# A change to a kernel

A Trainium2 kernel in raw Bass. Each change is traced through the code before it is run; then its result is given, and at the end why.

## The inputs

From the reference program:

~~~python
kernel_name = 'mk_hybrid_d2_jaxref_r8_174a96'
~~~

The reference program's inputs, by name, type and shape:

~~~text
L0_attn_a_x: float32 [2, 1024, 128]
L0_attn_a_Wq: float32 [1024, 128]
L0_attn_a_Wk: float32 [256, 128]
L0_attn_a_Wv: float32 [256, 128]
L0_attn_a_Wo: float32 [128, 1024]
L0_attn_a_qA: float32 [8, 128]
L0_attn_a_qB: float32 [1024, 8]
L0_attn_a_kA: float32 [8, 128]
L0_attn_a_kB: float32 [256, 8]
L0_attn_a_vA: float32 [8, 128]
L0_attn_a_vB: float32 [256, 8]
L0_attn_a_oA: float32 [8, 1024]
L0_attn_a_oB: float32 [128, 8]
L0_attn_b_Wq: float32 [128, 128]
L0_attn_b_bq: float32 [128]
L0_attn_b_Wk: float32 [128, 128]
L0_attn_b_bk: float32 [128]
L0_attn_b_Wv: float32 [128, 128]
L0_attn_b_bv: float32 [128]
L0_attn_b_Wo: float32 [128, 128]
L0_attn_b_bo: float32 [128]
L0_ffn_gate_query: float32 [16, 128]
L0_ffn_log_temp: float32 []
L0_ffn_w1: float32 [16, 128, 512]
L0_ffn_b1: float32 [16, 512]
L0_ffn_w2: float32 [16, 512, 128]
L0_ffn_b2: float32 [16, 128]
L1_attn_a_Wq: float32 [128, 128]
L1_attn_a_Wk: float32 [128, 128]
L1_attn_a_Wv: float32 [128, 128]
L1_attn_a_Wo: float32 [128, 128]
L1_attn_b_time_decay: float32 [128]
L1_attn_b_time_first: float32 [128]
L1_attn_b_time_mix_k: float32 [1, 1, 128]
L1_attn_b_time_mix_v: float32 [1, 1, 128]
L1_attn_b_time_mix_r: float32 [1, 1, 128]
L1_attn_b_W_key: float32 [128, 128]
L1_attn_b_W_value: float32 [128, 128]
L1_attn_b_W_receptance: float32 [128, 128]
L1_attn_b_W_output: float32 [128, 128]
L1_ffn_ln1_w: float32 [128]
L1_ffn_c_attn_w: float32 [128, 384]
L1_ffn_c_proj_w: float32 [128, 128]
L1_ffn_ln2_w: float32 [128]
L1_ffn_router_w: float32 [128, 8]
L1_ffn_w1: float32 [128, 2048]
L1_ffn_w2: float32 [2048, 128]
~~~

## The kernel

This version passes the check below. Parts that the changes do not touch are left out, as marked.

~~~python
from contextlib import ExitStack, contextmanager
import concourse.bass as bass
from concourse import mybir
import numpy as np
F32 = mybir.dt.float32
U32 = mybir.dt.uint32
BF16 = mybir.dt.bfloat16
F32R = mybir.dt.float32r
ALU = mybir.AluOpType
ACT = mybir.ActivationFunctionType
AX = mybir.AxisListType.X
P = 128
B, T = 2, 1024
NT = T // P
TT = B * NT
N = B * T
HALF = 512
MASKED = -1.0e30
NQ, NKV, HD, RANK = 16, 4, 64, 8
REP = NQ // NKV
LORA_SCALE = 16 / RANK
NH, HD8 = 16, 8
L0B_SCALE = 1.0 / np.sqrt(HD8 * 2.0) / 1.5
E0, DFF0, CAP, SINK = 16, 512, 32, 6
POOL_SLOTS = 3
LN_SERIES = 0.01
E1, F1, TOPK = 8, 256, 2
# ... lines 28 to 34 stand in the diff
        if self.names[name] > 1:
            name = f"{name}_{self.names[name]}"
        return self.ctx.enter_context(self.nc.sbuf_tensor(name, shape, dt))
@contextmanager
def phase(S, n_sems):
    sems = S.pool[:n_sems]
    with S.nc.Block() as block:
        yield block, sems
    nums = [s.num for s in sems]
    S.nc.multi_engine_barrier(list(S.nc.engines), sems_to_clear=range(min(nums), max(nums) + 1))
class Chain:
    def __init__(self, eng, sem):
        self.eng, self.sem, self.n = eng, sem, 0
# ... lines 48 to 51 left out
    def wait(self):
        self.eng.wait_ge(self.sem, self.n)
    def link(self, ins):
        self.mark(ins)
        self.wait()
def load(S, pairs):
    with phase(S, 1) as (block, (landed,)):
        @block.sync
        def _(sp):
            for dst, src in pairs:
                sp.dma_start(dst, src).then_inc(landed, 16)
            sp.wait_ge(landed, 16 * len(pairs))
def layer_norm(S, src, wcol=None):
# ... lines 65 to 90 left out
        def _(act):
            act.wait_ge(var_ready, 1)
            act.activation(S.rstd[:], S.rstd[:], ACT.Sqrt).then_inc(std_ready, 1)
            for g in range(TT // 4):
                act.wait_ge(tp_ready, g + 1)
                act.activation(S.XTf[:, g * HALF:(g + 1) * HALF], S.PS[:, g % 2, :], ACT.Copy,
                               scale=1.0 if wcol is None else wcol).then_inc(tp_read, 1)
class Unit:
    def __init__(self, chains, dst, bias=None, add_scale=None, rows=P, func=None, scale=None,
                 row_bias=None):
        self.chains, self.dst, self.bias, self.add_scale, self.rows = chains, dst, bias, add_scale, rows
        self.func, self.scale, self.row_bias = func, scale, row_bias
def products(S, units):
    on_dve = [u.add_scale is not None or u.row_bias is not None or (n % 2 == 0 and u.func is None) for n, u in enumerate(units)]
    before = [sum(on_dve[:n + 1]) for n in range(len(units))]
    def used(u):
        return max(sl.stop for sl, _ in u.chains)
    with phase(S, 3) as (block, (bank_ready, dve_read, act_read)):
# ... lines 109 to 121 left out
        def _(dve):
            for n, u in enumerate(units):
# ... lines 124 to 126 left out
                bank = S.PS[0:u.rows, n % 4, 0:used(u)]
                if u.add_scale is not None:
                    dve.scalar_tensor_tensor(u.dst, bank, u.add_scale, u.dst, ALU.mult, ALU.add).then_inc(dve_read, 1)
                elif u.row_bias is not None:
                    dve.tensor_tensor(u.dst.rearrange("p (t c) -> p t c", c=P), bank.rearrange("p (t c) -> p t c", c=P),
                                      u.row_bias.unsqueeze(1).to_broadcast([P, HALF // P, P]), ALU.add).then_inc(dve_read, 1)
                elif u.scale is not None:
                    dve.tensor_scalar(u.dst, bank, u.scale, None, ALU.mult).then_inc(dve_read, 1)
                elif u.bias is not None:
                    dve.tensor_scalar(u.dst, bank, u.bias, None, ALU.add).then_inc(dve_read, 1)
                else:
                    dve.tensor_copy(u.dst, bank).then_inc(dve_read, 1)
        @block.scalar
        def _(act):
            for n, u in enumerate(units):
# ... lines 142 to 144 left out
                bank = S.PS[0:u.rows, n % 4, 0:used(u)]
                act.activation(u.dst, bank, u.func or (ACT.Identity if u.bias is not None else ACT.Copy),
                               bias=u.bias if u.bias is not None else 0.0,
                               scale=u.scale if u.scale is not None else 1.0).then_inc(act_read, 1)
def channel_units(S, w, dst, src=None, bias=None, func=None, scale=None):
    src = S.XTf if src is None else src
    return [Unit([(slice(0, HALF), [(w, src[:, n * HALF:(n + 1) * HALF])])], dst[:, n * HALF:(n + 1) * HALF],
                 bias=bias, func=func, scale=scale) for n in range(N // HALF)]
def token_units(S, w, dst, src=None, add_scale=None, bias=None):
    src = S.XTf if src is None else src
    units = []
    for g in range(TT // 4):
        chains = [(slice(k * P, (k + 1) * P), [(src[:, (4 * g + k) * P:(4 * g + k + 1) * P], w)]) for k in range(4)]
        units.append(Unit(chains, dst[:, 4 * g:4 * g + 4, :].rearrange("p t c -> p (t c)"), add_scale=add_scale,
                          row_bias=bias))
    return units
def units_of(nk):
    out = []
    for side in range(2):
        js = range(4 * side, 4 * side + 4)
        for kt in range(nk(js[-1])):
            out.append((side, kt, P * next(n for n, j in enumerate(js) if nk(j) > kt)))
    return out
# ... lines 168 to 291 stand in the diff
            def scores(e):
# ... lines 293 to 428 stand in the diff
                        t0 = NT * b + 4 * side
# ... lines 430 to 472 stand in the diff
        def _(pe):
            for g in range(TT // 4):
                for k in range(4):
                    m = pe.transpose(S.PS[:, g, k * P:(k + 1) * P], AO[:, 4 * g + k, :], S.ident[:])
                m.then_inc(turned, 1)
        @block.vector
        def _(dve):
            for g in range(0, TT // 4, 2):
                dve.wait_ge(turned, g + 1)
                dve.tensor_copy(OT[:, g * HALF:(g + 1) * HALF], S.PS[:, g, :]).then_inc(dve_read, 1)
        @block.scalar
        def _(act):
            for g in range(1, TT // 4, 2):
                act.wait_ge(turned, g + 1)
                act.activation(OT[:, g * HALF:(g + 1) * HALF], S.PS[:, g, :], ACT.Copy).then_inc(act_read, 1)
def narrow_attention(S, Q, K, V, nk, tri, use_max):
# ... lines 489 to 504 stand in the diff
def split_b(t):
    return t.rearrange("p (b t) -> p b t", b=B)
RING = 18
def wide_heads(S, Kh, Kl, V, OT):
    PS, total = S.PS, B * REP * NT
    late = 2
    def item(s):
        ps, k = divmod(s, NT)
        return 2 * (ps // 2) + k % 2, 4 * (ps % 2) + k // 2
    with phase(S, 10) as (block, (rows_ready, max_done, exp_done, inv_done, normed, turned, act_copied, dve_copied, pv_done, o_read)):
        def scores(s):
            return PS[:, 2 * (s % 2):2 * (s % 2) + 2, :].rearrange("p a c -> p (a c)")
        @block.tensor
        def _(pe):
            for s in range(total + NT + late + 1):
                if s < total:
                    hh, j = item(s)
                    q, b = S.Qw[:, hh, j * P:(j + 1) * P], hh // REP
                    if s >= 2:
                        pe.wait_ge(exp_done, s - 1)
                    for c0 in (0, HALF):
# ... lines 526 to 529 left out
                if 0 <= t < total:
                    ps, kt = divmod(t, NT)
# ... lines 532 to 541 left out
                if 0 <= v < total:
                    ps, kt = divmod(v, NT)
# ... lines 544 to 592 left out
        def _(pool):
            for s in range(total):
                pool.wait_ge(inv_done, s + 1)
                pool.tensor_scalar(S.Pr[:, s % RING, :], S.Pr[:, s % RING, :], S.rinv4[:, s % 4:s % 4 + 1], None,
                                   ALU.mult).then_inc(normed, 1)
def attention_l0a(S, D):
    with ExitStack() as ctx:
        outer, S.ctx = S.ctx, ctx
        V = S.sb("l0a_v", [P, B, NT, HD])
        Kh, Kl = S.sb("l0a_kh", [P, B, T], F32R), S.sb("l0a_kl", [P, B, T], F32R)
        S.Qw = S.sb("l0a_qw", [P, B * REP, T], F32R)
        S.nmax4, S.rsum4, S.rinv4 = (S.sb(f"l0a_{x}", [P, 4]) for x in ("nmax", "rsum", "rinv"))
# ... lines 605 to 610 left out
        with S.nc.Fori(0, NKV) as g:
# ... lines 612 to 618 left out
            with ExitStack() as S.ctx:
                t_cos, t_sin = S.sb("l0a_tc", [P, 2, HALF]), S.sb("l0a_ts", [P, 2, HALF])
                t_sum, t_hi = S.sb("l0a_sum", [P, 2, HALF]), S.sb("l0a_hi", [P, 2, HALF], F32R)
                jobs = []
                for b in range(B):
                    heads = [(slice(HD * (h % 2), HD * (h % 2 + 1)), S.Qw[0:HD, REP * b + h, :], S.Qw[HD:P, REP * b + h, :])
# ... lines 625 to 646 left out
        S.ctx = outer
def rope_project(S, x, jobs, cosT, sinT, t_cos, t_sin, t_sum, t_hi):
    units = [(job, n) for job in jobs for n in range(T // HALF)]
    with phase(S, 6) as (block, (bank_ready, bank_read, summed, hi_done, lo_done, copied)):
        @block.tensor
        def _(pe):
            for u, ((b, w, ws, scale, targets), n) in enumerate(units):
                if u >= 2:
                    pe.wait_ge(bank_read, 2 * (u - 1))
                xn = x[:, b, n * HALF:(n + 1) * HALF]
                pe.matmul(S.PS[:, 2 * (u % 2), :], w, xn, start=True, stop=True)
                pe.matmul(S.PS[:, 2 * (u % 2) + 1, :], ws, xn, start=True, stop=True).then_inc(bank_ready, 1)
# ... lines 659 to 680 left out
        def _(pool):
            for u, ((b, w, ws, scale, targets), n) in enumerate(units):
                pool.wait_ge(bank_read, 2 * (u + 1))
                if u >= 2:
                    pool.wait_ge(lo_done, u - 1)
                    pool.wait_ge(copied, u - 1)
                pool.tensor_tensor(t_sum[:, u % 2, :], t_cos[:, u % 2, :], t_sin[:, u % 2, :], ALU.add).then_inc(summed, 1)
        @block.scalar
        def _(act):
            for u, ((b, w, ws, scale, targets), n) in enumerate(units):
                act.wait_ge(summed, u + 1)
                act.activation(t_hi[:, u % 2, :], t_sum[:, u % 2, :], ACT.Copy, scale=scale).then_inc(hi_done, 1)
                for ch, hi, lo in targets:
                    ins = act.activation(hi[:, n * HALF:(n + 1) * HALF], t_sum[ch, u % 2, :], ACT.Copy, scale=scale)
                ins.then_inc(copied, 1)
def moe_l0(S, D):
    with ExitStack() as ctx:
        outer, S.ctx = S.ctx, ctx
        tA, dA = S.sb("snk_t", [P, NT, B * E0]), S.sb("snk_d", [P, NT, B * E0])
        R = B * E0
# ... lines 701 to 719 left out
        PS = S.PS
        with phase(S, 9) as (block, (lg, dve_done, to_act, from_act, tp, bc, spread, columns, landed)):
# ... lines 722 to 779 left out
            def _(dve):
# ... lines 781 to 789 left out
                def wide(x):
# ... lines 791 to 890 left out
            def _(pool):
                for s in range(NS - POOL_SLOTS, NS):
                    pool.tensor_scalar(OHT[:, s, :], S.iota[:], idxc[:, s:s + 1], gc[:, s:s + 1],
                                       ALU.is_equal, ALU.mult)
# ... lines 895 to 904 left out
        units = []
# ... lines 906 to 913 left out
        S.ctx = outer
def attention_l0b(S, D):
    with ExitStack() as ctx:
        outer, S.ctx = S.ctx, ctx
        Q, K, V = (S.sb(f"l0b_{x}", [P, N]) for x in "qkv")
        w, bias = S.w["L0_attn_b"], S.b_rows
        with ExitStack() as S.ctx:
# ... lines 921 to 924 left out
            chunks = [(QKt[:, i, NT * b:NT * (b + 1), :], (Q, K)[i][:, b * T:(b + 1) * T]) for i in range(2) for b in range(B)]
            with phase(S, 9) as (block, (squared, summed, rooted, inverse, done, divided, turned, copied, halved)):
# ... lines 927 to 938 left out
                def _(dve):
                    ch = Chain(dve, done)
                    def total(c):
# ... lines 942 to 945 left out
                    for c, (x, out) in enumerate(chunks):
# ... lines 947 to 951 left out
                        heads = x.rearrange("p t (h e) -> p t h e", e=HD8)
# ... lines 953 to 965 left out
                def _(pool):
                    pool.tensor_scalar(half_bo[:], bias[:, 3, :], 0.5, None, ALU.mult).then_inc(halved, 1)
                    pool.wait_ge(halved, 1)
                    pool.tensor_tensor(S.X[:], S.X[:], half_bo[:].unsqueeze(1).to_broadcast([P, TT, P]), ALU.add)
        S.ctx = ctx
        OT = narrow_attention(S, Q, K, V, lambda j: j + 1, "diag", False)
        products(S, token_units(S, w["o"], S.X, src=OT, add_scale=0.5))
        S.ctx = outer
def attention_l1a(S, D):
    with ExitStack() as ctx:
        outer, S.ctx = S.ctx, ctx
        Q, K, V = (S.sb(f"l1a_{x}", [P, N]) for x in "qkv")
# ... lines 978 to 982 left out
        S.ctx = outer
def block_l1(S, D):
    with ExitStack() as ctx:
        outer, S.ctx = S.ctx, ctx
# ... lines 987 to 989 left out
            def _(dve):
                dve.tensor_copy(Y[:], S.XN[:]).then_inc(copied, 1)
        layer_norm(S, Y, wcol=S.ln1[:])
# ... lines 993 to 1000 left out
        S.ctx = ctx
        layer_norm(S, Y, wcol=S.ln2[:])
# ... lines 1003 to 1005 left out
            def _(dve):
                dve.tensor_tensor(S.X[:], S.X[:], Y[:], ALU.add).then_inc(added, 1)
        S.ctx = outer
def moe_l1(S, D, Y):
# ... lines 1010 to 1015 left out
    PS = S.PS
# ... lines 1017 to 1021 left out
        def _(sp):
            load_pair(sp, 0, 0, first)
            sp.wait_ge(first, 32)
        psr = PS[:, 0, 0:TT * E1].rearrange("p (t e) -> p t e", e=E1)
        @block.tensor
        def _(pe):
            for t in range(TT):
                m = pe.matmul(psr[:, t, :], S.XTf[:, t * P:(t + 1) * P], S.w["router"], start=True, stop=True)
            m.then_inc(routed, 1)
        @block.scalar
        def _(act):
            act.wait_ge(shifted, 1)
            act.activation(ex[:], lo[:], ACT.Exp).then_inc(exped, 1)
# ... lines 1035 to 1064 left out
            def _(sp):
                load_pair(sp, 1, body * 2 + 1, landed)
                sp.wait_ge(y_ready, 8)
                load_pair(sp, 0, body * 2 + 2, following)
                sp.wait_ge(landed, 32)
                sp.wait_ge(following, 32)
# ... lines 1071 to 1112 left out
def rwkv(S, D):
    with ExitStack() as ctx:
        outer, S.ctx = S.ctx, ctx
# ... lines 1116 to 1118 left out
        K, V, R = (S.sb(f"rw_{x}", [P, N]) for x in "kvr")
# ... lines 1120 to 1135 left out
            def _(act):
                act.activation(wdec[:], S.tdecay[:], ACT.Exp).then_inc(to_act, 1)
# ... lines 1138 to 1140 left out
            def _(act):
                for i in range(3):
                    act.activation(split_b(mixes[i]), Xs[:, :, 1:T1], ACT.Copy, scale=S.tmix[:, i:i + 1]).then_inc(scaled, 1)
            @block.vector
            def _(dve):
                for i in range(3):
                    dve.wait_ge(scaled, i + 1)
                    out = split_b(mixes[i])
                    dve.scalar_tensor_tensor(out, Xs[:, :, 0:T], om[:, i:i + 1], out, ALU.mult, ALU.add)
        products(S, [unit for name, dst, src in (("k", K, mix), ("v", V, A), ("r", R, Bc))
                     for unit in channel_units(S, S.w["rwkv"][name], dst, src=src, func=ACT.Sigmoid if name == "r" else None)])
# ... lines 1152 to 1205 left out
        S.ctx = outer
SQUARES = ["l0b_q", "l0b_k", "l0b_v", "l0b_o", "l1a_q", "l1a_k", "l1a_v", "l1a_o", "c_proj",
           "rw_k", "rw_v", "rw_r", "rw_o"]
PACKED = [(n, P) for n in SQUARES + ["ident", "hidden", "hidden_t", "group", "ones"]] + [
    ("c_attn", 3 * P), ("router", E1), ("gq", E0), ("ln1", 1), ("ln2", 1), ("tmix", 3),
    ("tdecay", 1), ("tfirst", 1), ("iota", T), ("tokid", NT)]
def program(nc, D, out, layers=range(8)):
    with ExitStack() as ctx:
        S = Stage(nc, ctx)
        S.X, S.XN = S.sb("x_res", [P, TT, P]), S.sb("x_norm", [P, TT, P])
        S.XTf = S.sb("x_norm_t", [P, N])
        S.stats, S.mv, S.rstd = S.sb("ln_stats", [P, TT, 6]), S.sb("ln_mv", [P, TT, 2]), S.sb("ln_rstd", [P, TT])
        S.PS = ctx.enter_context(nc.psum_tensor("psum_banks", [P, 8, HALF], F32))
        packed, c0, at = S.sb("packed", [P, sum(w for _, w in PACKED)]), 0, {}
        for name, w in PACKED:
            at[name], c0 = packed[:, c0:c0 + w], c0 + w
        S.ident, S.group, S.ones, S.iota, S.tokid = (at[x] for x in ("ident", "group", "ones", "iota", "tokid"))
        S.ln1, S.ln2, S.tmix, S.tdecay, S.tfirst = (at[x] for x in ("ln1", "ln2", "tmix", "tdecay", "tfirst"))
        S.gq = at["gq"]
        S.ident_b, S.ones_b, S.tri_q = (S.sb(x, [P, P], BF16) for x in ("ident_b", "ones_b", "tri_q"))
        S.tri_k = S.sb("tri_k", [P, HALF], BF16)
        S.w = {"L0_attn_b": {x: at[f"l0b_{x}"] for x in "qkvo"}, "L1_attn_a": {x: at[f"l1a_{x}"] for x in "qkvo"},
               "c_attn": at["c_attn"], "c_proj": at["c_proj"], "router": at["router"],
               "rwkv": {x: at[f"rw_{x}"] for x in "kvro"}}
        S.b_rows = S.sb("b_rows", [P, 4, P])
        S.ltemp = S.sb("ltemp", [P, 1])
        S.q_parts, S.k_parts = (nc.dram_tensor(n, (B, 3, HD8, NH, T), BF16).ap() for n in ("q_parts", "k_parts"))
# ... lines 1233 to 1237 left out
            def _(dve):
                dve.memset(S.ones_b[:], 1.0)
                dve.tensor_copy(S.ident_b[:], S.ident[:])
                dve.tensor_copy(S.tri_q[:], at["hidden"])
                dve.tensor_copy(S.tri_k.rearrange("p (r q) -> p r q", q=P), at["hidden_t"].unsqueeze(1).to_broadcast([P, 4, P]))
# ... lines 1243 to 1248 left out
            def _(sp):
                sp.dma_start(out.rearrange("(t p) c -> p t c", p=P), S.X[:]).then_inc(stored, 16)
                sp.wait_ge(stored, 16)
# ... lines 1252 to 1255 left out
    half = np.concatenate([np.arange(0, HD, 2), np.arange(1, HD, 2)])
    swap = np.concatenate([half[HD // 2:], half[:HD // 2]])
    cols = []
    for g in range(NKV):
        q, k, v = [], [], []
        for pair in range(2):
# ... lines 1262 to 1264 left out
        for order in (half, swap):
# ... lines 1266 to 1316 left out
~~~

## The check

Each version is built for the chip and then run in the instruction-level simulator with its race detector on. The run must end, and the outputs must be finite and agree with the reference within bounds. A version can fail by a data race, a semaphore race, a deadlock, NaN or inf, wrong values, a read of memory that it has not written, or a refusal by the build. The simulator fills memory that was never written with NaN and refuses most reads of bytes that still belong to an earlier tile.

## Change 1, to the kernel above

~~~diff
--- before.py
+++ after.py
@@ -28,7 +28,7 @@
 class Stage:
     def __init__(self, nc, ctx):
         self.nc, self.ctx = nc, ctx
-        self.pool = [ctx.enter_context(nc.semaphore(f"stage_sem{n}")) for n in range(26)]
+        self.pool = [ctx.enter_context(nc.semaphore(f"stage_sem{n}")) for n in range(27)]
         self.names = {}
     def sb(self, name, shape, dt=F32):
         self.names[name] = self.names.get(name, 0) + 1
@@ -168,124 +168,153 @@
 PBUFS, LAG = 4, 2
 def row_jobs(nk):
     if nk(NT - 1) == 1:
-        return [("window", (i,), 0) for i in range(4)]
-    wide = [("wide", (i,), j) for j in (7, 6, 5, 4) for i in range(4)]
-    small = [("two", (a, a + 1), j) for j in (3, 2) for a in (0, 2)] + [("four", (0, 1, 2, 3), j) for j in (1, 0)]
-    out = []
-    for n, job in enumerate(wide):
-        out.append(job)
-        if n % 3 == 1 and small:
-            out.append(small.pop(0))
-    return out + small
+        return [("window", (i,), side) for side in range(2) for i in range(4)], []
+    return ([("quads", (a, a + 1), 0) for a in (0, 2)] + [("pairs", (i,), 1) for i in range(4)]
+            + [(kind, (i,), j) for kind, j in (("three", 2), ("full", 3)) for i in range(4)],
+            [(kind, (i,), j) for kind, j in (("full", 4), ("full", 5), ("three", 6), ("full", 6), ("full", 7)) for i in range(4)])
 def side_jobs(ng, nu, nk, use_max, lead):
     steps = [[] for _ in range(ng * nu + LAG + 5)]
+    def spread(events, s0, n):
+        for k, e in enumerate(events):
+            steps[s0 + k * n // len(events)].append(e)
     if use_max:
-        per, last = row_jobs(nk), max(1, nu - 3)
+        first, second = row_jobs(nk)
         for g in range(ng):
-            if g < lead:
-                steps[0] += [("rows", g, job) for job in per] + [("turn", g, 0)]
+            jobs = [("rows", g, job) for job in first + second]
+            whole = ("turn", g, (0, 1))
+            if g >= lead:
+                s0 = 1 + (g - lead) * nu
+                late = 3 if g == lead and second else 0
+                spread(jobs, s0 + late, max(1, nu - 2 - late))
+                steps[s0 + max(1, nu - 3)].append(whole)
+            elif second:
+                steps[0] += jobs[:len(first)] + [("turn", g, (0,))]
+                spread(jobs[len(first):], 1, 3)
+                steps[3].append(("turn", g, (1,)))
             else:
-                s0 = 1 + (g - lead) * nu
-                for n, job in enumerate(per):
-                    steps[s0 + n * last // len(per)].append(("rows", g, job))
-                steps[s0 + last].append(("turn", g, 0))
+                steps[0] += jobs + [whole]
     units = units_of(nk)
     for g in range(ng):
         for side in range(2):
-            steps[1 + g * nu + last_unit(units, side) + LAG + 2].append(("divide", g, side))
-    return steps
-def four_heads(S, AO, nk, tri, use_max, SLOTS):
+            steps[1 + g * nu + last_unit(units, side) + LAG + 1].append(("divide", g, side))
+    return [sorted(events, key=lambda e: e[0] != "rows") for events in steps]
+def last_unit(units, side):
+    return max(u for u, x in enumerate(units) if x[0] == side)
+def four_heads(S, Q, K, V, AO, nk, tri, use_max, SLOTS):
     units, PS, nu, ng = units_of(nk), S.PS, len(units_of(nk)), B * NH // 4
     lead = 0 if not use_max else 2 if nu < 4 else 1
     steps = side_jobs(ng, nu, nk, use_max, lead)
     order = [e for events in steps for e in events]
     number = {e: n for n, e in enumerate(order)}
-    last_rows = {g: max((n for n, e in enumerate(order) if e[0] == "rows" and e[1] == g), default=-1) for g in range(ng)}
-    hpe, base, width = (1, 4, 2 * HALF) if use_max else (2, 2, HALF)
-    K = 75 if use_max else 72
+    turns = [e for e in order if e[0] == "turn"]
+    turn_at = {e: k for k, e in enumerate(turns)}
+    last_rows = {e: max(n for n in range(number[e]) if order[n][:2] == ("rows", e[1])) for e in turns}
+    pairs, ring = (2, (4, 5, 6)) if use_max else (3, (6,))
+    rows_of_stack = 75 if use_max else 72
     keys = P * nk(NT - 1)
     n_load = 4 if keys == T else 6
     total = ng * nu
+    second_batch = {(0, 1, 2)[i] if nu < 4 else (1, 4, 7)[i]: i for i in range(3)}
+    chunks = [(split_b(x)[:, b, :], dst, b) for b in range(B) for x, dst in ((Q, S.q_parts), (K, S.k_parts))]
     def masked_units(U):
         return sum(meets(units[V % nu]) for V in range(U + 1))
     def meets(unit):
         side, kt, _ = unit
         return tri == "window" or 4 * side <= kt < 4 * side + 4
-    with phase(S, 19) as (block, sems):
+    def c_landed(e):
+        return 64 * sum(f[1] % SLOTS == e[1] % SLOTS for f in turns[:turn_at[e] + 1])
+    with phase(S, 27) as (block, sems):
         (cols_ready, exp_done, masked, pv_done, evicted, job_ready, job_read, split_done, c_split, c_copied,
-         summed) = sems[:11]
-        loaded, c_loaded = sems[11:15], sems[15:19]
-        def pair(e, w):
-            m = number[e] % 2
-            return PS.rearrange("p a c -> p (a c)")[:, m * width:m * width + w]
-        def c_psum(g):
-            return pair(("turn", g, 0), 64)[0:96, :].bitcast(BF16)
+         summed, part_done, rest_dve, rest_pool, zeroed, v_ready, ones_set) = sems[:17]
+        stored, loaded, c_loaded = sems[17:19], sems[19:23], sems[23:27]
+        def spare(e, w):
+            return PS[:, ring[number[e] % len(ring)], 0:w]
+        def c_psum(e):
+            return spare(e, 64)[0:48 * len(e[2]), :].bitcast(BF16)
         def slot(g, i):
             return 4 * (g % SLOTS) + i
         @block.sync
         def _(sp):
             def load_group(g):
+                b, h0 = divmod(4 * g, NH)
                 if g >= SLOTS:
-                    sp.wait_ge(cols_ready, (g - SLOTS + 1) * nu * 4 // hpe)
-                b, h0 = divmod(4 * g, NH)
+                    sp.wait_ge(cols_ready, 2 * nu * (g - SLOTS + 1))
+                sp.wait_ge(stored[b], 16 * 6)
                 at = slice(slot(g, 0), slot(g, 0) + 4)
                 if keys == T:
                     sp.dma_start(S.Kst[0:72, at, :],
                                  S.k_parts[b, :, :, h0:h0 + 4, :].rearrange("j d h t -> (j d) h t").unsqueeze(0).to_broadcast([3, 24, 4, T])).then_inc(loaded[g % SLOTS], 16)
                 else:
                     for copy in range(3):
-                        sp.dma_start(S.Kst[24 * copy:24 * (copy + 1), at, 0:keys],
+                        sp.dma_start(S.Kst[24 * copy:24 * (copy + 1), at, :],
                                      S.k_parts[b, :, :, h0:h0 + 4, 0:keys].rearrange("j d h t -> (j d) h t")).then_inc(loaded[g % SLOTS], 16)
                 for part in range(3):
                     sp.dma_start(S.Qst[24 * part:24 * (part + 1), at, :],
                                  S.q_parts[b, part, :, h0:h0 + 4, :].unsqueeze(0).to_broadcast([3, HD8, 4, T])).then_inc(loaded[g % SLOTS], 16)
-            def load_c(g):
-                sp.wait_ge(c_copied, g + 1)
-                for part in range(3):
-                    sp.dma_start(S.Qst[72 + part:73 + part, slot(g, 0):slot(g, 0) + 4, :],
-                                 S.ct[32 * part:32 * (part + 1), g % 2, :]).then_inc(c_loaded[g % SLOTS], 16)
-            for g in range(min(SLOTS, ng)):
+            def load_c(e):
+                k, g, sides = turn_at[e], e[1], e[2]
+                w = 12 * len(sides)
+                sp.wait_ge(c_copied, k + 1)
+                for i in range(4):
+                    sp.dma_start(S.Qst[72:75, slot(g, i), HALF * sides[0]:HALF * (sides[-1] + 1)],
+                                 S.ct[w * i:w * (i + 1), k % 2, :]).then_inc(c_loaded[g % SLOTS], 16)
+            if use_max:
+                for row in range(72, 75):
+                    sp.dma_start(S.Kst[row:row + 1, :, :], S.ones_b[0:4 * SLOTS * keys // P, :]).then_inc(ones_set, 16)
+            def store_batch(b):
+                for i in range(3):
+                    for n in (2 * b, 2 * b + 1):
+                        sp.wait_ge(part_done, 2 * i + n % 2 + 6 * b + 1)
+                        sp.dma_start(chunks[n][1][b, i].rearrange("d h t -> h d t"), S.parts[:, n % 2, i, :]).then_inc(stored[b], 16)
+            store_batch(0)
+            for g in range(SLOTS):
                 load_group(g)
+            for e in turns:
+                if e[1] < lead:
+                    load_c(e)
+            store_batch(1)
             for g in range(ng):
-                if use_max:
-                    if g == 0:
-                        for early in range(lead):
-                            load_c(early)
-                    if g + lead < ng:
-                        load_c(g + lead)
+                for e in turns:
+                    if e[1] == g + lead and g + lead >= lead:
+                        load_c(e)
                 if g + SLOTS < ng:
                     load_group(g + SLOTS)
         @block.tensor
         def _(pe):
             def cols(U, i):
-                (g, u), n = divmod(U, nu), (4 * U + i) // hpe
+                (g, u), n = divmod(U, nu), (4 * U + i) // 2
                 side, kt, c0 = units[u]
                 if i == 0 and u == 0:
                     pe.wait_ge(loaded[g % SLOTS], 16 * n_load * (g // SLOTS + 1))
-                    if use_max:
-                        pe.wait_ge(c_loaded[g % SLOTS], 48 * (g // SLOTS + 1))
-                if i % hpe == 0 and n >= 2:
-                    pe.wait_ge(exp_done, n - 1)
-                m = pe.matmul(PS[:, base + n % 2 * hpe + i % hpe, c0:HALF], S.Kst[0:K, slot(g, i), kt * P:(kt + 1) * P],
-                              S.Qst[0:K, slot(g, i), side * HALF + c0:(side + 1) * HALF], start=True,
+                if i == 0 and use_max and kt == 0:
+                    pe.wait_ge(c_loaded[g % SLOTS], c_landed(next(e for e in turns if e[1] == g and side in e[2])))
+                    if U == 0:
+                        pe.wait_ge(ones_set, 48)
+                if i % 2 == 0 and n >= pairs:
+                    pe.wait_ge(exp_done, n - pairs + 1)
+                bank = 2 * (n % pairs) + i % 2
+                m = pe.matmul(PS[:, bank, c0:HALF], S.Kst[0:rows_of_stack, slot(g, i), kt * P:(kt + 1) * P],
+                              S.Qst[0:rows_of_stack, slot(g, i), side * HALF + c0:(side + 1) * HALF], start=True,
                               stop=not (use_max and meets(units[u])), skip_group_check=True)
                 if use_max and meets(units[u]):
                     c1 = HALF if tri == "window" else c0 + P
-                    m = pe.matmul(PS[:, base + n % 2 * hpe + i % hpe, c0:c1], S.ident_b[:], S.tri_k[:, 0:c1 - c0], start=False,
+                    m = pe.matmul(PS[:, bank, c0:c1], S.ident_b[:], S.tri_k[:, 0:c1 - c0], start=False,
                                   stop=True, skip_group_check=True)
-                if i % hpe == hpe - 1:
+                if i % 2:
                     m.then_inc(cols_ready, 1)
             def values(U):
                 g, u = divmod(U, nu)
                 side, kt, c0 = units[u]
                 b, h0 = divmod(4 * g, NH)
-                pe.wait_ge(exp_done, 4 * (U + 1) // hpe)
+                pe.wait_ge(exp_done, 2 * (U + 1))
+                if u == 0 and h0 == 0:
+                    pe.wait_ge(v_ready, b + 1)
                 if not use_max and meets(units[u]):
                     pe.wait_ge(masked, masked_units(U))
-                if kt == 0 and g >= 1:
-                    pe.wait_ge(evicted, 2 * (g - 1) + side + 1)
+                if kt == 0 and U:
+                    pe.wait_ge(evicted, 2 * g + side)
                 for i in range(4):
-                    m = pe.matmul(PS[32 * i:32 * (i + 1), 6 + side, c0:HALF], S.Vx[:, NT * b + kt, h0 + i, :],
+                    m = pe.matmul(PS[32 * i:32 * (i + 1), 7, c0:HALF], S.Vx[:, NT * b + kt, h0 + i, :],
                                   S.Pt[:, U % PBUFS, i, c0:HALF], start=kt == 0, stop=u == last_unit(units, side),
                                   skip_group_check=True)
                 m.then_inc(pv_done, 1)
@@ -293,136 +322,186 @@
                 _, g, (kind, heads, j) = e
                 if number[e] == 0 or order[number[e] - 1][:2] != ("rows", g):
                     pe.wait_ge(loaded[g % SLOTS], 16 * n_load * (g // SLOTS + 1))
-                where = pair(e, 2 * HALF)
-                def piece(i, jq, at, w, first):
-                    return pe.matmul(where[:, at:at + w], S.Qst[0:72, slot(g, i), jq * P:(jq + 1) * P],
-                                     S.Kst[0:72, slot(g, i), 0:w], start=first, stop=False, skip_group_check=True)
-                def hide(out, n):
-                    return pe.matmul(out, S.ident_b[:], S.tri_q[:].unsqueeze(1).to_broadcast([P, n, P]), start=False, stop=True,
-                                     skip_group_check=True)
-                if kind == "wide":
-                    w = (j + 1) * P
-                    pe.matmul(where[:, 0:HALF], S.Qst[0:72, slot(g, heads[0]), j * P:(j + 1) * P],
-                              S.Kst[0:72, slot(g, heads[0]), 0:HALF], start=True, stop=True, skip_group_check=True)
-                    pe.matmul(where[:, HALF:w], S.Qst[0:72, slot(g, heads[0]), j * P:(j + 1) * P],
-                              S.Kst[0:72, slot(g, heads[0]), HALF:w], start=True, stop=False, skip_group_check=True)
-                    m = hide(where[:, w - P:w].unsqueeze(1), 1)
-                elif kind == "two":
-                    w = (j + 1) * P
+                bank = spare(e, HALF)
+                def piece(i, jq, at, k0, k1, first):
+                    return pe.matmul(bank[:, at:at + k1 - k0], S.Qst[0:72, slot(g, i), jq * P:(jq + 1) * P],
+                                     S.Kst[0:72, slot(g, i), k0:k1], start=first, stop=False, skip_group_check=True)
+                def hide(out):
+                    return pe.matmul(out, S.ident_b[:], S.tri_q[:].unsqueeze(1).to_broadcast([P, out.shape[1], P]), start=False,
+                                     stop=True, skip_group_check=True)
+                i = heads[0]
+                if kind == "full":
+                    m = piece(i, j, 0, 0, HALF, True)
+                    if j == 3:
+                        m = hide(bank[:, 3 * P:].unsqueeze(1))
+                elif kind == "three":
+                    k0 = (j - 2) * P
+                    piece(i, j, 0, k0, k0 + 3 * P, True)
+                    m = hide(bank[:, 2 * P:3 * P].unsqueeze(1))
+                elif kind == "pairs":
+                    piece(i, 1, 0, 0, 2 * P, True)
+                    piece(i, 5, 2 * P, HALF, HALF + 2 * P, False)
+                    m = hide(bank.rearrange("p (n c) -> p n c", n=2)[:, :, P:])
+                elif kind == "quads":
                     for n, i in enumerate(heads):
-                        piece(i, j, HALF * n, w, True)
-                        m = hide(where[:, HALF * n + w - P:HALF * n + w].unsqueeze(1), 1)
-                elif kind == "four":
-                    w = (j + 1) * P
-                    by = HALF // w
-                    for n0 in range(0, 4, by):
-                        for n in range(n0, n0 + min(by, 4)):
-                            piece(heads[n], j, w * n, w, n == n0)
-                        m = hide(where[:, w * n0:w * n0 + HALF].rearrange("p (n c) -> p n c", c=w)[:, :, w - P:w], by)
+                        piece(i, 0, 2 * P * n, 0, P, n == 0)
+                        piece(i, 4, 2 * P * n + P, HALF, HALF + P, False)
+                    m = hide(bank.rearrange("p (n c) -> p n c", n=4))
                 else:
-                    for side in range(2):
-                        for n in range(4):
-                            piece(heads[0], 4 * side + n, HALF * side + P * n, P, n == 0)
-                        m = hide(where[:, HALF * side:HALF * (side + 1)].rearrange("p (n c) -> p n c", c=P), 4)
+                    for n in range(4):
+                        piece(i, 4 * j + n, P * n, 0, P, n == 0)
+                    m = hide(bank.rearrange("p (n c) -> p n c", n=4))
                 return m
             def side_job(e):
                 n = number[e]
-                if n >= 2:
-                    pe.wait_ge(job_read, n - 1)
+                if n >= len(ring):
+                    pe.wait_ge(job_read, n - len(ring) + 1)
                 if e[0] == "rows":
                     m = scores(e)
                 elif e[0] == "turn":
-                    pe.wait_ge(c_split, e[1] + 1)
-                    m = pe.transpose(c_psum(e[1]), S.cs[:, e[1] % 2].rearrange("p a j -> p (a j)"), S.ident_b[:])
+                    pe.wait_ge(c_split, turn_at[e] + 1)
+                    m = pe.transpose(c_psum(e), S.cs[:, turn_at[e] % 2, 0:48 * len(e[2])], S.ident_b[:])
                 else:
                     out = 2 * e[1] + e[2]
                     pe.wait_ge(evicted, out + 1)
                     for t in range(4):
-                        m = pe.transpose(pair(e, HALF)[:, t * P:(t + 1) * P], S.Oc[:, out % 2, t * P:(t + 1) * P], S.ident[:])
+                        m = pe.transpose(spare(e, HALF)[:, t * P:(t + 1) * P], S.Oc[:, out % 2, t * P:(t + 1) * P], S.ident[:])
                 m.then_inc(job_ready, 1)
             for s, events in enumerate(steps):
                 U = s - 1
-                for i in range(4):
-                    if 0 <= U < total:
-                        cols(U, i)
-                    if i == 1 and 0 <= U - LAG < total:
-                        values(U - LAG)
-                    if i < 3 and i < len(events):
-                        side_job(events[i])
-                for e in events[3:]:
+                mid = sum(e[0] == "rows" for e in events) // 2 if U >= 0 else 0
+                if 0 <= U < total:
+                    cols(U, 0)
+                    cols(U, 1)
+                for e in events[:mid]:
                     side_job(e)
+                if 0 <= U - LAG < total:
+                    values(U - LAG)
+                if 0 <= U < total:
+                    cols(U, 2)
+                    cols(U, 3)
+                for e in events[mid:]:
+                    side_job(e)
+        def evict(eng, V):
+            (g, u), side = divmod(V, nu), units[V % nu][0]
+            if u == last_unit(units, side):
+                out = 2 * g + side
+                eng.wait_ge(pv_done, V + 1)
+                if out >= 2:
+                    eng.wait_ge(job_read, number["divide", (out - 2) // 2, out % 2] + 1)
+                if use_max:
+                    eng.activation(S.Oc[:, out % 2, :], PS[:, 7, :], ACT.Copy).then_inc(evicted, 1)
+                else:
+                    eng.tensor_copy(S.Oc[:, out % 2, :], PS[:, 7, :]).then_inc(evicted, 1)
         @block.scalar
         def _(act):
-            for s in range(len(steps)):
+            def parts(b, i):
+                for n in (2 * b, 2 * b + 1):
+                    if i:
+                        if b == 0:
+                            act.wait_ge(rest_dve, 2 * (i - 1) + n % 2 + 1)
+                        else:
+                            act.wait_ge(rest_pool, 2 * (i - 1) + n % 2 + 1)
+                    elif b:
+                        act.wait_ge(stored[0], 16 * 6)
+                    act.activation(S.parts[:, n % 2, i, :], chunks[n][0], ACT.Copy).then_inc(part_done, 1)
+            for i in range(3):
+                parts(0, i)
+            for s in range(1, total + LAG + 2):
                 U = s - 1
-                if 0 <= U < total:
-                    side, kt, c0 = units[U % nu]
-                    if U >= PBUFS:
-                        act.wait_ge(pv_done, U - PBUFS + 1)
-                    for i in range(0, 4, hpe):
-                        n = (4 * U + i) // hpe
+                if U in second_batch:
+                    parts(1, second_batch[U])
+                for half in range(2):
+                    if U < total:
+                        side, kt, c0 = units[U % nu]
+                        if U >= PBUFS and half == 0:
+                            act.wait_ge(pv_done, U - PBUFS + 1)
+                        n = 2 * U + half
                         act.wait_ge(cols_ready, n + 1)
-                        bank = base + n % 2 * hpe
-                        act.activation(S.Pt[:, U % PBUFS, i:i + hpe, c0:HALF], PS[:, bank:bank + hpe, c0:HALF], ACT.Exp).then_inc(exp_done, 1)
-                V = U - LAG - 1
-                if 0 <= V < total:
-                    (g, u), side = divmod(V, nu), units[V % nu][0]
-                    if u == last_unit(units, side):
-                        out = 2 * g + side
-                        act.wait_ge(pv_done, V + 1)
-                        if out >= 2:
-                            act.wait_ge(job_read, number["divide", (out - 2) // 2, out % 2] + 1)
-                        act.activation(S.Oc[:, out % 2, :], PS[:, 6 + side, :], ACT.Copy).then_inc(evicted, 1)
+                        bank = 2 * (n % pairs)
+                        act.activation(S.Pt[:, U % PBUFS, 2 * half:2 * half + 2, c0:HALF], PS[:, bank:bank + 2, c0:HALF], ACT.Exp).then_inc(exp_done, 1)
+                    if use_max and half == 0 and 0 <= U - LAG < total:
+                        evict(act, U - LAG)
         @block.gpsimd
         def _(pool):
-            if not use_max:
-                for U in range(total):
-                    side, kt, c0 = units[U % nu]
-                    if meets(units[U % nu]):
-                        pool.wait_ge(exp_done, 4 * (U + 1) // hpe)
-                        block_of = S.Pt[:, U % PBUFS, :, c0:c0 + P]
-                        pool.affine_select(block_of, block_of, pattern=[[0, 4], [1, P]], compare_op=ALU.is_ge, fill=0.0, base=0,
-                                           channel_multiplier=-1).then_inc(masked, 1)
+            pool.memset(S.Vx[:], 0.0).then_inc(zeroed, 1)
+            pool.wait_ge(zeroed, 1)
+            pool.memset(S.Vx[:, :, :, HD8:HD8 + 1], 1.0)
+            for b in range(B):
+                pool.tensor_copy(S.Vx[:, NT * b:NT * (b + 1), :, 0:HD8], V[:, b].rearrange("p t (h e) -> p t h e", e=HD8)).then_inc(v_ready, 1)
+            for U in range(total):
+                if U in second_batch:
+                    i = second_batch[U]
+                    for n in (2, 3):
+                        pool.wait_ge(part_done, 6 + 2 * i + n % 2 + 1)
+                        if i < 2:
+                            x = chunks[n][0]
+                            pool.tensor_tensor(x, x, S.parts[:, n % 2, i, :], ALU.subtract).then_inc(rest_pool, 1)
+                side, kt, c0 = units[U % nu]
+                if not use_max and meets(units[U % nu]):
+                    pool.wait_ge(exp_done, 2 * (U + 1))
+                    block_of = S.Pt[:, U % PBUFS, :, c0:c0 + P]
+                    pool.affine_select(block_of, block_of, pattern=[[0, 4], [1, P]], compare_op=ALU.is_ge, fill=0.0, base=0,
+                                       channel_multiplier=-1).then_inc(masked, 1)
         @block.vector
         def _(dve):
             own = Chain(dve, split_done)
-            def parts(g):
-                x, out = S.nmax[:, g % 2].rearrange("p i j -> p (i j)"), S.cs[:, g % 2]
-                dve.wait_ge(job_read, last_rows[g] + 1)
-                own.link(dve.tensor_copy(out[:, 0, :], x))
-                own.link(dve.tensor_tensor(x, x, out[:, 0, :], ALU.subtract))
-                own.link(dve.tensor_copy(out[:, 1, :], x))
-                own.link(dve.tensor_tensor(x, x, out[:, 1, :], ALU.subtract))
-                dve.tensor_copy(out[:, 2, :], x).then_inc(c_split, 1)
-            for events in steps:
+            for i in range(2):
+                for n in range(2):
+                    dve.wait_ge(part_done, 2 * i + n + 1)
+                    x = chunks[n][0]
+                    dve.tensor_tensor(x, x, S.parts[:, n, i, :], ALU.subtract).then_inc(rest_dve, 1)
+            def split_shift(e):
+                k, g, sides = turn_at[e], e[1], e[2]
+                dve.wait_ge(job_read, last_rows[e] + 1)
+                if 1 in sides and nk(NT - 1) > 1:
+                    later = S.nmax[:, g % 2, :, 4:8]
+                    own.link(dve.tensor_tensor(later, later, S.nmax[:, g % 2, :, 8:12], ALU.min))
+                x = S.nmax[:, g % 2, :, 4 * sides[0]:4 * sides[-1] + 4]
+                out = S.cs[:, k % 2, 0:48 * len(sides)].rearrange("p (i a j) -> p i a j", i=4, a=3)
+                for a in range(2):
+                    own.link(dve.tensor_copy(out[:, :, a], x))
+                    own.link(dve.tensor_tensor(x, x, out[:, :, a], ALU.subtract))
+                dve.tensor_copy(out[:, :, 2], x).then_inc(c_split, 1)
+            for s, events in enumerate(steps):
+                V = s - 1 - LAG
+                if not use_max and 0 <= V < total:
+                    evict(dve, V)
                 for e in events:
                     n, (what, g, job) = number[e], e
                     if what == "rows":
                         kind, heads, j = job
+                        i = heads[0]
                         dve.wait_ge(job_ready, n + 1)
-                        w = (j + 1) * P
-                        if kind == "window":
-                            scores, out = pair(e, 2 * HALF).rearrange("p (j k) -> p j k", k=P), S.nmax[:, g % 2, heads[0], :]
-                        elif kind == "two":
-                            scores, out = pair(e, 2 * HALF).rearrange("p (n k) -> p n k", n=2)[:, :, 0:w], S.nmax[:, g % 2, heads[0]:heads[1] + 1, j]
+                        best = S.nmax[:, g % 2]
+                        if kind == "full":
+                            scores, out = spare(e, HALF), best[:, i, j:j + 1]
+                        elif kind == "three":
+                            at = j if j < 4 else j + 4
+                            scores, out = spare(e, 3 * P), best[:, i, at:at + 1]
+                        elif kind == "pairs":
+                            scores, out = spare(e, HALF).rearrange("p (n k) -> p n k", n=2), best[:, i, 1:10:8]
+                        elif kind == "quads":
+                            scores, out = spare(e, HALF).rearrange("p (m n k) -> p m n k", m=2, n=2), best[:, i:i + 2, 0:9:8]
                         else:
-                            scores = pair(e, len(heads) * w).rearrange("p (n k) -> p n k", k=w)
-                            out = S.nmax[:, g % 2, heads[0]:heads[-1] + 1, j]
+                            scores, out = spare(e, HALF).rearrange("p (n k) -> p n k", n=4), best[:, i, 4 * j:4 * j + 4]
                         dve.tensor_reduce(out, scores, AX, ALU.max, negate=True).then_inc(job_read, 1)
-                        if n == last_rows[g]:
-                            parts(g)
+                        for t in turns:
+                            if last_rows[t] == n:
+                                split_shift(t)
                     elif what == "turn":
+                        k = turn_at[e]
                         dve.wait_ge(job_ready, n + 1)
-                        if g >= 2:
-                            dve.wait_ge(c_loaded[(g - 2) % SLOTS], 48 * ((g - 2) // SLOTS + 1))
-                        dve.tensor_copy(S.ct[0:96, g % 2, :], c_psum(g)).then_inc(c_copied, 1)
-                        dve.wait_ge(c_copied, g + 1)
+                        if k >= 2:
+                            dve.wait_ge(c_loaded[turns[k - 2][1] % SLOTS], c_landed(turns[k - 2]))
+                        dve.tensor_copy(S.ct[0:48 * len(job), k % 2, :], c_psum(e)).then_inc(c_copied, 1)
+                        dve.wait_ge(c_copied, k + 1)
                         dve.sem_inc(job_read, 1)
                     else:
                         side, (b, h0) = job, divmod(4 * g, NH)
                         out = 2 * g + side
                         dve.wait_ge(job_ready, n + 1)
-                        bank = pair(e, HALF).rearrange("p (t i r) -> p t i r", i=4, r=32)
+                        bank = spare(e, HALF).rearrange("p (t i r) -> p t i r", i=4, r=32)
                         inv = S.rinv[:, out % 2]
                         dve.reciprocal(inv, bank[:, :, :, HD8]).then_inc(summed, 1)
                         dve.wait_ge(summed, out + 1)
@@ -430,43 +509,6 @@
                         dve.tensor_tensor(AO[:, t0:t0 + 4, HD8 * h0:HD8 * (h0 + 4)].rearrange("p t (i d) -> p t i d", d=HD8),
                                           bank[:, :, :, 0:HD8], inv.unsqueeze(3).to_broadcast([P, 4, 4, HD8]),
                                           ALU.mult).then_inc(job_read, 1)
-def last_unit(units, side):
-    return max(u for u, x in enumerate(units) if x[0] == side)
-def split_heads(S, jobs, V):
-    chunks = [(split_b(x)[:, b, :], dst, b) for x, dst in jobs for b in range(B)]
-    order = [(n, i) for pair in (range(0, 2), range(2, 4)) for i in range(3) for n in pair]
-    made = {ni: k + 1 for k, ni in enumerate(order)}
-    left = {ni: k + 1 for k, ni in enumerate(ni for ni in order if ni[1] < 2)}
-    with phase(S, 4) as (block, (part_done, rest_done, stored, zeroed)):
-        @block.gpsimd
-        def _(pool):
-            pool.memset(S.Vx[:], 0.0).then_inc(zeroed, 1)
-            pool.wait_ge(zeroed, 1)
-            pool.memset(S.Vx[:, :, :, HD8:HD8 + 1], 1.0)
-            for b in range(B):
-                pool.tensor_copy(S.Vx[:, NT * b:NT * (b + 1), :, 0:HD8], V[:, b].rearrange("p t (h e) -> p t h e", e=HD8))
-        @block.scalar
-        def _(act):
-            for n, i in order:
-                if i:
-                    act.wait_ge(rest_done, left[n, i - 1])
-                act.activation(S.parts[:, n, i, :], chunks[n][0], ACT.Copy).then_inc(part_done, 1)
-        @block.vector
-        def _(dve):
-            for n, i in order:
-                if i < 2:
-                    dve.wait_ge(part_done, made[n, i])
-                    xb = chunks[n][0]
-                    dve.tensor_tensor(xb, xb, S.parts[:, n, i, :], ALU.subtract).then_inc(rest_done, 1)
-        @block.sync
-        def _(sp):
-            for row in range(72, 75):
-                sp.dma_start(S.Kst[row:row + 1, :, :], S.ones_b[0:S.Kst.shape[1] * NT, :]).then_inc(stored, 16)
-            for n, i in order:
-                sp.wait_ge(part_done, made[n, i])
-                dst, b = chunks[n][1:]
-                sp.dma_start(dst[b, i].rearrange("d h t -> h d t"), S.parts[:, n, i, :]).then_inc(stored, 16)
-            sp.wait_ge(stored, 16 * (len(order) + 3))
 def turn_tokens(S, AO, OT):
     with phase(S, 3) as (block, (turned, dve_read, act_read)):
         @block.tensor
@@ -489,16 +531,12 @@
     with ExitStack() as ctx:
         outer, S.ctx = S.ctx, ctx
         SLOTS = 4 if len(units_of(nk)) < 4 else 3
-        S.Qst, S.Kst = S.sb("q_stack", [P, 4 * SLOTS, T], BF16), S.sb("k_stack", [P, 4 * SLOTS, T], BF16)
-        S.Vx = S.sb("v_ones", [P, TT, NH, 32])
+        S.Qst, S.Kst = S.sb("q_stack", [P, 4 * SLOTS, T], BF16), S.sb("k_stack", [P, 4 * SLOTS, P * nk(NT - 1)], BF16)
+        S.Vx, S.parts = S.sb("v_ones", [P, TT, NH, 32]), S.sb("parts", [P, 2, 3, T], BF16)
+        S.Pt, S.Oc, S.rinv = S.sb("probs", [P, PBUFS, 4, HALF]), S.sb("o_sum", [P, 2, HALF]), S.sb("sum_inv", [P, 2, 4, 4])
+        S.nmax, S.cs, S.ct = S.sb("neg_max4", [P, 2, 4, 12]), S.sb("c_split4", [P, 2, 96], BF16), S.sb("c_turned4", [P, 2, P], BF16)
         AO = K.rearrange("p (t c) -> p t c", c=P)
-        with ExitStack() as S.ctx:
-            S.parts = S.sb("parts", [P, 4, 3, T], BF16)
-            split_heads(S, [(Q, S.q_parts), (K, S.k_parts)], V.rearrange("p (b t c) -> p b t c", b=B, c=P))
-        with ExitStack() as S.ctx:
-            S.Pt, S.Oc, S.rinv = S.sb("probs", [P, PBUFS, 4, HALF]), S.sb("o_sum", [P, 2, HALF]), S.sb("sum_inv", [P, 2, 4, 4])
-            S.nmax, S.cs, S.ct = S.sb("neg_max4", [P, 2, 4, NT]), S.sb("c_split4", [P, 2, 3, 4 * NT], BF16), S.sb("c_turned4", [P, 2, P], BF16)
-            four_heads(S, AO, nk, tri, use_max, SLOTS)
+        four_heads(S, Q, K, V.rearrange("p (b t c) -> p b t c", b=B, c=P), AO, nk, tri, use_max, SLOTS)
         turn_tokens(S, AO, Q)
         S.ctx = outer
     return Q
~~~

### Trace

1. Hunks in order.
- `Stage`: the pool grows from 26 to 27 semaphores.
- `row_jobs`/`side_jobs`: new row-maximum jobs (`quads`, `pairs`, `three`, `full`, `window`). The first group's shift is turned in two halves, and divides come one step earlier.
- `four_heads` set-up: score banks are 0..3 with max and 0..5 without. The spare ring is 4,5,6 or 6, and value sums use bank 7.
- SP: the part stores, ones rows, group loads and shift loads are merged into one queue.
- PE: bank numbers, `piece`/`hide`, and the place of side jobs.
- ACT, Pool and DVE: the bf16 split is folded in, eviction moves to ACT (max) or DVE (no max), and `split_shift` is added.
- `split_heads` is removed.
- `narrow_attention`: `S.Kst` is `P * nk(NT - 1)` wide, `parts` is [P,2,3,T], `nmax` is [P,2,4,12], `cs` is [P,2,96].

2. Semaphores: 17 + 2 + 4 + 4 = 27 equals `phase(S, 27)` and the pool. This agrees.

3. Space, causal case, bytes per partition. Qst 24576, Kst 24576, Vx 32768, parts 12288, Pt 32768, Oc 4096, rinv 128, nmax 384, cs 384, ct 512 make 132480. Printed residents are X, XN, XTf 24576; statistics 576; packed 3751·4 = 15004; bf16 constants 1792; b_rows 2048; ltemp 4: 44000. Q, K, V add 24576, and a further 8192 for `Y` in the block gives 209248. The Trainium skill's page on SBUF gives about 208 KiB usable. The margin is about 3,600, but lines 1233 to 1237 are left out, so the total is not complete. It fits on what is printed.

4. Does the split race on `parts`? Batch 0: ACT increments `part_done` to 1,2 (i=0), 3,4 and 5,6. DVE subtracts after `2 * i + n + 1`, and ACT waits on `rest_dve` before the next part. Batch 1 rewrites the same buffer after `stored[0]` reaches 96 = 6 DMAs, and DVE's last readers were waited for by `rest_dve` 3 and 4. Pool waits for 7,8 then 9,10, and ACT waits on `rest_pool` 1..4. The last pair, 11 and 12, feeds the stores. Every access is ordered.

5. Removed block: its `stored` wait covered loads of `q_parts`. Now `sp.wait_ge(stored[b], 16 * 6)` does, at the full count. Vx: `zeroed` precedes the ones memset, and `v_ready` `b + 1` precedes `values` at h0 = 0. The ones memset has no increment, but it precedes `tensor_copy` on Pool; each Q7 core is strict FIFO (the Trainium skill's TensorE page), so completion of the copy on all cores covers it. The ones rows of Kst are covered by `ones_set` 48 at U = 0. Shapes: 12·1024/128 = 96 source rows, or 16·128/128 = 16, both equal in element count.

6. AO aliases K. The first divide writes K's b=0 columns after cols of group 0, hence after `stored[0]`, hence after ACT's last read of chunk 1. The b=1 columns are written for g ≥ 4, whose load waits for `stored[1]` = 96. This is closed.

7. Path without max (l0b), nu = 12. cols n waits `exp_done` n − 2 for three bank pairs. DVE evicts V = 3 at step 6, and its divide is at step 1+3+2+1 = 7. `values(4)` has kt == 0 and waits for evicted ≥ 1, satisfied by that eviction. The evict of out = 2 waits for divide out 0, many steps earlier. The divide's bank 6 waits for the previous `job_read`. Pool at U = 4 waits for `part_done` 9, which ACT emits before its exps of U = 4. No cycle.

8. Window path, nu = 2, lead 2, four slots. Rows of g = 2 are in step 1 and its turn in step 2; cols start in step 5. SP reaches `store_batch(1)` after two shift loads. It needs ACT at U = 2, which needs only group 0's cols. Group 4 needs `cols_ready` 4 and `stored[1]`; its rows are in step 5. ACT evicts V at U = V + 2 after half 0; PE runs `values(V)` between the two halves. Evict V needs divide V − 2, in step V + 2, one step before. This drains. Last trip: V = 15 is evicted at U = 17, inside `range(1, total + LAG + 2)`.

9. Shift loads: whole turns give 24 rows per head (a,j) to [3,1024]; half turns give 12 rows to [3,512]. Four DMAs make 64 per turn. In the causal case turns 0 and 1 share `c_loaded[0]`. Could turn 1's increments meet the wait for 64? PE passes that wait at U = 0, step 1, before its turn 1 in step 3, so none is in flight earlier.

10. Causal maximum jobs, column by column of `nmax`. Quads write `0:9:8`, columns 0 and 8 (queries 0 with keys 0:128, queries 4 with keys 512:640). Pairs write `1:10:8`, columns 1 and 9 (queries 5 with 512:768). `three` j=2 writes column 2. `full` j=3 writes column 3. `full` 4, 5, 6, 7 write columns 4, 5, 6, 7. `three` 6 has k0 = 4·128 = 512 and at = 6 + 4 = 10.

11. Who writes column 11? Queries of tile 7 against keys 512:1024 need it. `full` always runs `piece(i, j, 0, 0, HALF, True)`, keys 0:512, and its output is `best[:, i, j:j + 1]`. No other job has j = 7, and no memset of `S.nmax` is printed in this phase. Column 11 stays unwritten in both g%2 halves.

12. Who reads it? `split_shift`, when `1 in sides and nk(NT - 1) > 1`: `ALU.min` of `S.nmax[:, g % 2, :, 4:8]` with `S.nmax[:, g % 2, :, 8:12]`. That includes column 11 for every head, at the second turn of group 0. The value goes through cs, ct and Qst rows 72..74 into the scores of the last 128 queries. If stale finite bytes lay there, softmax's shift invariance could hide it; fresh bytes are NaN.

13. Is this path reached? `attention_l0b` passes `False`. The calls of `attention_l1a` and any in `block_l1` are left out. The old code kept `wide`, `two` and `four` jobs and lead 1 for nu ≥ 4 with max, which only a causal call with max would use. A live call is likely but not printed.

14. Weighing: the orderings traced close, and the space sum fits on visible lines. The one fault is the read of `nmax` column 11, independent of schedule, met wherever a causal layer uses the maximum. The forecast is a read of memory this version never writes; a pass would need the causal maximum path unused.

Verdict before the run: it reads memory that it has not written, or goes out of bounds (chance of passing: 23 in 100).

### Result

The version read memory that it had not written, or went out of bounds.

~~~text
RuntimeError: Attempt to read data for sbuf tensor neg_max4_3 (id: 141) accessed memory that's partially uninitialized
~~~

## Trying a fix

Step 11 found it. `neg_max4_3` is the third allocation of `neg_max4`, and "partially uninitialized" fits its unwritten column 11, read by the `ALU.min` in `split_shift`. A repair must supply tile 7's maximum over keys 512:1024: dropping the read would lose those keys from the shift.

~~~diff
--- before.py
+++ after.py
@@ -172,5 +172,5 @@
     return ([("quads", (a, a + 1), 0) for a in (0, 2)] + [("pairs", (i,), 1) for i in range(4)]
             + [(kind, (i,), j) for kind, j in (("three", 2), ("full", 3)) for i in range(4)],
-            [(kind, (i,), j) for kind, j in (("full", 4), ("full", 5), ("three", 6), ("full", 6), ("full", 7)) for i in range(4)])
+            [(kind, (i,), j) for kind, j in (("full", 4), ("full", 5), ("three", 6), ("full", 6), ("full", 7), ("last", 7)) for i in range(4)])
 def side_jobs(ng, nu, nk, use_max, lead):
     steps = [[] for _ in range(ng * nu + LAG + 5)]
@@ -335,4 +335,7 @@
                     if j == 3:
                         m = hide(bank[:, 3 * P:].unsqueeze(1))
+                elif kind == "last":
+                    piece(i, j, 0, HALF, T, True)
+                    m = hide(bank[:, 3 * P:].unsqueeze(1))
                 elif kind == "three":
                     k0 = (j - 2) * P
@@ -477,4 +480,6 @@
                         if kind == "full":
                             scores, out = spare(e, HALF), best[:, i, j:j + 1]
+                        elif kind == "last":
+                            scores, out = spare(e, HALF), best[:, i, j + 4:j + 5]
                         elif kind == "three":
                             at = j if j < 4 else j + 4
~~~

Four `last` jobs per group write column 11 from one bank of 512 keys, with the diagonal block hidden, before `split_shift` reads it. Job numbers, ring banks and `last_rows` are computed from the event list, so the waits follow the four added jobs, and no space is added. The turns stay in their steps, behind the sorted rows. The remaining risk is a race or wrong value behind the first fault; the traced waits make a pass likely. Chance of passing: 85 in 100.

The patched version passed the check.

The run confirms that column 11 was the only fault that this check met; the patched version was not run on a chip. The patch cures it: four `last` jobs per group supply the missing maximum and keep the narrower jobs, the shared queue and the split first turn. It gives up no overlap that the change set out to gain, but adds four products, four mask matmuls and four reductions per group.

## Why change 1 failed

The deciding rule is the check's own: a DVE read of bytes that the version has not written is refused. Before the change, each `wide` job reduced all of a tile's keys, `(j + 1) * P` of them, into one column `j` of eight, so no second column per tile existed to be missed.

A chip would be exposed too (not run). The code feeds whatever bytes lie there into the shift. A very negative one drives every exp of the affected queries to zero, and a harmlessly large one leaves a shift that ignores half of tile 7's keys.

The trace in hindsight. Steps 10 to 12 decided it and hold: they listed the writers column by column and followed the read into `split_shift`. Step 1 errs in one detail that did not matter: with the maximum, eviction was already on ACT and stays there; only the path without it moves, to DVE. Recounted and right: 27 semaphores, 132480 and 209248 bytes, divide step 7, V = 15 evicted at U = 17.

Step 13 rested on left-out calls in calling a causal use of the maximum likely. The message settles it: only the maximum path reads a `neg_max4` tile, and only the causal branch reads a column that no job wrote (the window branch leaves 8:12 unwritten too, but never reads them). Step 3's total leaned on left-out lines and an assumed `Y`; the build got as far as simulation, so space was not refused. The orderings closed in steps 4 to 9 fit the pass of the patched version, which keeps those lines; that says nothing of a chip.

To carry over. When a change splits one reduction into partial results that are later combined, list each column that the combining read covers and name the job that writes it, checking that the partial jobs together cover every key range that each tile's result needs.
